# A change to a kernel

A Trainium2 kernel in Tile for eight cores. Each change is traced through the code before it is run; then its result is given, and at the end why.

## The inputs

From the reference program:

~~~python
kernel_name = 'mk_sandwich_d1_jaxref_r2_b403cd'
_drawn_inputs = setup_float32
def setup_float32(seed: int=0):
    np.random.seed(seed)
    _w = jnp.asarray
    def _L0_attn_setup():
        import jax, jax.numpy as jnp
        import numpy as np
        H = 16
        W = 64
        NEG = -1000000000.0
        def _neighborhood(t, nb):
            tp = jnp.pad(t, ((0, 0), (W, W), (0, 0), (0, 0)))
            idx = jnp.arange(nb)[:, None] * W + jnp.arange(3 * W)[None, :]
            return tp[:, idx]
        key = jax.random.key(0)
        k0, k1, k2 = jax.random.split(key, 3)
        B, N, C = (2, 2048, 512)
        x = jax.random.normal(k0, (B, N, C), dtype=jnp.float32)
        w_qkv = jax.random.normal(k1, (C, 3 * C), dtype=jnp.float32) * 0.02
        w_out = jax.random.normal(k2, (C, C), dtype=jnp.float32) * 0.02
        b_out = jnp.zeros((C,), dtype=jnp.float32)
        return {'x': x, 'w_qkv': w_qkv, 'w_out': w_out, 'b_out': b_out}
    _L0_attn_in = _L0_attn_setup()
    def _L0_ffn_setup():
        import jax, jax.numpy as jnp
        import numpy as np
        B, N, D = (4, 1024, 512)
        SPARSITY = 0.01
        key = jax.random.key(0)
        k1, k2, k3 = jax.random.split(key, 3)
        x = jax.random.normal(k1, (B, N, D), dtype=jnp.float32)
        spatial = jax.random.normal(k2, (D, D), dtype=jnp.float32) * 0.02
        freq = jnp.fft.fft(spatial, axis=-1)
        k = int(D * SPARSITY)
        mag = jnp.abs(freq)
        kth = jax.lax.top_k(mag, k)[0][:, -1:]
        w_sparse = jnp.where(mag >= kth, freq, 0.0 + 0j)
        bias = jax.random.normal(k3, (D,), dtype=jnp.float32) * 0.01
        return {'x': x, 'w_freq_real': jnp.real(w_sparse).astype(jnp.float32), 'w_freq_imag': jnp.imag(w_sparse).astype(jnp.float32), 'bias': bias}
    _L0_ffn_in = _L0_ffn_setup()
    _d = {'L0_attn_x': _L0_attn_in['x'], 'L0_attn_w_qkv': _L0_attn_in['w_qkv'], 'L0_attn_w_out': _L0_attn_in['w_out'], 'L0_attn_b_out': _L0_attn_in['b_out'], 'L0_ffn_w_freq_real': _L0_ffn_in['w_freq_real'], 'L0_ffn_w_freq_imag': _L0_ffn_in['w_freq_imag'], 'L0_ffn_bias': _L0_ffn_in['bias']}
    _x0 = _d['L0_attn_x']
    _d['L0_attn_x'] = jax.random.normal(jax.random.fold_in(jax.random.key(0), 1), (2, 8192, 512), dtype=_x0.dtype)
    del _x0
    return _d
def setup_float32(seed=0):
    import zlib
    import numpy as np
    out = dict(_drawn_inputs(seed))
    spreads = {'L0_attn_b_out': (0.0, 0.1)}
    factors = {'L0_ffn_bias': 8.0}
    for name, (base, spread) in spreads.items():
        noise = np.random.default_rng([zlib.crc32(name.encode()), seed]).standard_normal(out[name].shape)
        drawn = base * np.exp(spread * noise) if base else spread * noise
        out[name] = jnp.asarray(drawn.astype(out[name].dtype))
    for name, factor in factors.items():
        out[name] = (out[name] * factor).astype(out[name].dtype)
    return out
def setup_inputs():
    return {k: jnp.asarray(v).astype(jnp.bfloat16) for k, v in setup_float32(0).items()}
~~~

## The kernel

This version passes the check below.

~~~python
import math
import ml_dtypes
import numpy as np
import concourse.bass as bass
from concourse import mybir
F32 = mybir.dt.float32
BF16 = mybir.dt.bfloat16
ACT = mybir.ActivationFunctionType
ALU = mybir.AluOpType
NT = 2048
C = 512
H = 16
DH = 32
W = 64
EPS = 1e-5
SCALE = DH ** -0.5
def input_shard_spec():
    return {}
def _bf(a):
    return np.ascontiguousarray(np.asarray(a, np.float32)).astype(ml_dtypes.bfloat16)
def _constants(nc):
    n = np.arange(C)
    ang = 2.0 * np.pi * ((n[:, None] * n[None, :]) % C) / C
    cos, sin = np.cos(ang), np.sin(ang)
    cs = np.stack([cos.reshape(4, 128, C), (-sin).reshape(4, 128, C)], 0)
    cs = cs.transpose(2, 0, 1, 3)
    rows = []
    for r in range(8):
        cr, sr = cos[:, 64 * r:64 * r + 64], sin[:, 64 * r:64 * r + 64]
        a = np.concatenate([cr, -sr], 1).reshape(4, 128, 128)
        b = np.concatenate([sr, cr], 1).reshape(4, 128, 128)
        rows.append(np.stack([a, b], 0).transpose(2, 0, 1, 3))
    k, q = np.arange(128)[:, None], np.arange(64)[None, :]
    band = ((k - q >= 0) & (k - q <= 63)).astype(np.float32)
    edges = np.zeros((8, 128, 2, 64), np.float32)
    for r in range(8):
        first, last = band.copy(), band.copy()
        if r % 4 == 0:
            first[:32] = 0
        if r % 4 == 3:
            last[96:] = 0
        edges[r, :, 0], edges[r, :, 1] = first, last
    return dict(
        cs=nc.inline_tensor(_bf(cs), name="k_cs"),
        csr=nc.inline_tensor(_bf(np.stack(rows, 0)), name="k_csr"),
        band=nc.inline_tensor(_bf(band), name="k_band"),
        edges=nc.inline_tensor(_bf(edges), name="k_edges"),
        ident=nc.inline_tensor(_bf(np.eye(128)), name="k_ident"),
    )
def kernel(tc, ins, outs):
    nc = tc.nc
    con = _constants(nc)
    x = ins["L0_attn_x"][:, :, :].rearrange("b n c -> (b n) c")
    out = outs[0][:, :, :].rearrange("b n c -> (b n) c")
    groups = [list(range(8))]
    pid = nc.sync.partition_id()
    QN = 256
    NP = NT // QN
    def evac(out_ap, in_ap, act):
        if act:
            nc.scalar.copy(out_ap, in_ap)
        else:
            nc.vector.tensor_copy(out_ap, in_ap)
    with (
        tc.sbuf_pool(name="const", bufs=1) as kp,
        tc.sbuf_pool(name="big", bufs=1) as big,
        tc.sbuf_pool(name="work", bufs=2) as wk,
        tc.sbuf_pool(name="ppool", bufs=3) as pp,
        tc.sbuf_pool(name="small", bufs=8) as sm,
        tc.tile_pool(name="dram", bufs=1, space=bass.MemoryType.DRAM) as dp,
        tc.psum_pool(name="ps_s", bufs=1) as ps_s,
        tc.psum_pool(name="ps_o", bufs=1) as ps_o,
        tc.psum_pool(name="ps_m", bufs=2) as ps_m,
    ):
        setup = tc.sbuf_pool(name="setup", bufs=1)
        su = setup.__enter__()
        row0 = pid * NT
        xs = {}
        def load_x(i, parts=1):
            t = wk.tile([128, 4, C], BF16, name="xin", bufs=2)
            n = 4 // parts
            for a in range(parts):
                nc.sync.dma_start(
                    out=t[:, n * a:n * a + n],
                    in_=x[bass.ds(row0 + 512 * i + 128 * n * a, 128 * n), :].rearrange("(t p) c -> p t c", p=128),
                )
            xs[i] = t
        wqkv = kp.tile([128, 4, 3 * C], BF16, name="wqkv")
        wv = ins["L0_attn_w_qkv"][:, :].rearrange("(k p) n -> p k n", p=128)
        ident = kp.tile([128, 128], BF16, name="ident")
        load_x(0, 4)
        xh = kp.tile([64, C], BF16, name="xh")
        rl = 32 * ((pid * 511) // 8)
        rr = 32 * (((pid + 1) * 511 + 7) // 8)
        nc.sync.dma_start(out=xh[0:32, :], in_=x[bass.ds(rl, 32), :])
        nc.sync.dma_start(out=xh[32:64, :], in_=x[bass.ds(rr, 32), :])
        xg = kp.tile([128, C], BF16, name="xg")
        xgv = x.rearrange("(g s) c -> g s c", s=W)
        nc.sync.dma_start(out=xg[:], in_=xgv[bass.ds((pid // 4) * 128, 128), 0, :])
        nc.scalar.dma_start(out=ident[:], in_=con["ident"][:, :])
        for a in (1, 0, 2):
            nc.scalar.dma_start(out=wqkv[:, :, C * a:C * a + C], in_=wv[:, :, C * a:C * a + C])
        band = kp.tile([128, 64], BF16, name="band")
        nc.sync.dma_start(out=band[:], in_=con["band"][:, :])
        edges = kp.tile([128, 2, 64], BF16, name="edges")
        nc.sync.dma_start(out=edges[:], in_=con["edges"][bass.ds(pid, 1), :, :, :].rearrange("o p e q -> p (o e) q"))
        load_x(1, 2)
        csr = su.tile([128, 2, 4, 128], BF16, name="csr")
        nc.sync.dma_start(
            out=csr[:], in_=con["csr"][bass.ds(pid, 1), :, :, :, :].rearrange("o p a k n -> p (o a) k n")
        )
        wfr = su.tile([128, 2, 4, C], BF16, name="wfr")
        nc.sync.dma_start(
            out=wfr[:, 0], in_=ins["L0_ffn_w_freq_real"][:, :].rearrange("(k p) n -> p k n", p=128)
        )
        nc.sync.dma_start(
            out=wfr[:, 1], in_=ins["L0_ffn_w_freq_imag"][:, :].rearrange("(k p) n -> p k n", p=128)
        )
        cs = su.tile([128, 2, 4, C], BF16, name="cs")
        nc.sync.dma_start(out=cs[:], in_=con["cs"][:, :, :, :])
        wo_raw = su.tile([128, 4, C], BF16, name="wo_raw")
        nc.sync.dma_start(
            out=wo_raw[:], in_=ins["L0_attn_w_out"][:, :].rearrange("(k p) n -> p k n", p=128)
        )
        bo_raw = su.tile([128, C], BF16, name="bo_raw")
        nc.sync.dma_start(out=bo_raw[:], in_=ins["L0_attn_b_out"][None, :].to_broadcast([128, C]))
        bf_raw = su.tile([128, C], BF16, name="bf_raw")
        nc.sync.dma_start(out=bf_raw[:], in_=ins["L0_ffn_bias"][None, :].to_broadcast([128, C]))
        nhalf = kp.tile([128, 2], F32, name="nhalf")
        nc.gpsimd.memset(nhalf[:], -0.5)
        def rsqrt_eps(dst, src):
            n, w = src.shape[0], src.shape[1]
            nc.gpsimd.tensor_scalar(dst, src, EPS, None, op0=ALU.add)
            nc.gpsimd.tensor_tensor(dst, dst, nhalf[:n, :w], op=ALU.pow)
        masks = []
        def make_masks():
            for v in range(3):
                m = kp.tile([128, 4, 64], BF16, name=f"mask{v}")
                nc.vector.tensor_copy(m[:], band[:, None, :].to_broadcast([128, 4, 64]))
                if v == 0:
                    nc.vector.tensor_copy(m[:, 0], edges[:, 0])
                if v == 2:
                    nc.vector.tensor_copy(m[:, 3], edges[:, 1])
                masks.append(m)
        xc = big.tile([128, 16, C], BF16, name="xc")
        mv = big.tile([128, 16, 2], F32, name="mv")
        xnT = big.tile([128, 4, NT + 64], BF16, name="xnT")
        xgT = big.tile([128, 4, 128], BF16, name="xgT")
        xn_of = {}
        def ln_rows(src, rows, key):
            st = sm.tile([128, 6], F32, name="st")
            m = sm.tile([128, 2], F32, name="mv1")
            nc.vector.bn_stats(st[:rows], src)
            nc.vector.bn_aggr(m[:rows], st[:rows])
            rs = sm.tile([128, 1], F32, name="rs1")
            rsqrt_eps(rs[:rows], m[:rows, 1:2])
            xn = wk.tile([128, C], BF16, name="xn", bufs=4)
            nc.vector.tensor_scalar(
                xn[:rows], src, m[:rows, 0:1], rs[:rows, 0:1], op0=ALU.subtract, op1=ALU.mult
            )
            xn_of[key] = xn
        def ln_dve(*tiles):
            i0, n = tiles[0], len(tiles)
            for i in tiles:
                st = sm.tile([128, 6], F32, name="st")
                nc.vector.bn_stats(st[:], xs[i // 4][:, i % 4])
                nc.vector.bn_aggr(mv[:, i], st[:])
            rs = sm.tile([128, 2], F32, name="rs2")
            rsqrt_eps(rs[:, :n], mv[:, i0:i0 + n, 1])
            for i in tiles:
                src = xs[i // 4][:, i % 4]
                xn = wk.tile([128, C], BF16, name="xn", bufs=4)
                nc.vector.tensor_scalar(
                    xn[:], src, mv[:, i, 0:1], rs[:, i - i0:i - i0 + 1], op0=ALU.subtract, op1=ALU.mult
                )
                nc.gpsimd.tensor_tensor(xc[:, i], src, mv[:, i, 0:1].to_broadcast([128, C]), op=ALU.subtract)
                xn_of[i] = xn
        def transposed(xn, rows):
            pt = ps_m.tile([128, 4, 128], BF16, name="mm")
            for k in range(4):
                nc.tensor.transpose(pt[:, k, :rows], xn[:rows, 128 * k:128 * k + 128], ident[:rows, :rows])
            return pt
        def ln_pe(i, act=True):
            pt = transposed(xn_of.pop(i), 128)
            evac(xnT[:, :, 32 + 128 * i:160 + 128 * i], pt[:], act)
        kT = big.tile([128, 4, NT + 64], BF16, name="kT")
        kgT = big.tile([128, 4, 128], BF16, name="kgT")
        v1 = big.tile([128, 17, H, DH + 1], BF16, name="v1")
        v2 = big.tile([128, 16, H, DH + 1], BF16, name="v2")
        vg = big.tile([128, H, DH + 1], BF16, name="vg")
        nc.gpsimd.memset(v1[:, :, :, DH:DH + 1], 1.0)
        nc.gpsimd.memset(vg[:, :, DH:DH + 1], 1.0)
        def proj_T(dst, src, col, act=True):
            n = dst.shape[-1]
            p = ps_m.tile([128, 512], F32, name="mm")
            for k in range(4):
                nc.tensor.matmul(
                    p[:, :n], lhsT=wqkv[:, k, col:col + 128], rhs=src[:, k, :], start=k == 0, stop=k == 3
                )
            evac(dst, p[:, :n], act)
        def proj_v(dst, src, rows, act=True):
            p = ps_m.tile([128, 512], F32, name="mm")
            for k in range(4):
                nc.tensor.matmul(
                    p[:rows], lhsT=src[:, k, :], rhs=wqkv[:, k, 2 * C:3 * C], start=k == 0, stop=k == 3
                )
            evac(dst, p[:rows].rearrange("p (h d) -> p h d", d=DH), act)
        qTs = {}
        def q_item(c, g, lo=0, hi=512):
            def fn():
                if c not in qTs:
                    qTs[c] = wk.tile([128, 4, 512], BF16, name="qT")
                proj_T(qTs[c][:, g, lo:hi], xnT[:, :, 512 * c + 32 + lo:512 * c + 32 + hi], 128 * g)
            return (1.05 * (hi - lo) / 512 + .05, fn)
        def k_item(lo, hi, g):
            def fn():
                proj_T(kT[:, g, lo:hi], xnT[:, :, lo:hi], C + 128 * g)
            return (1.05 * (hi - lo) / 512 + .05, fn)
        def kg_item(g):
            return (0.3, lambda: proj_T(kgT[:, g], xgT[:, :, :], C + 128 * g))
        def v_item(j):
            def fn():
                rows = 128 if j < 16 else 64
                proj_v(v1[:rows, j, :, 0:DH], xnT[:, :, 128 * j:128 * j + rows], rows)
            return (1.05, fn)
        def v2_item(p):
            def fn():
                lo, hi = 2 * p, 2 * p + 2
                nc.sync.dma_start(out=v2[0:64, lo:hi], in_=v1[64:128, lo:hi])
                nc.sync.dma_start(out=v2[64:128, lo:hi], in_=v1[0:64, lo + 1:hi + 1])
            return (0.0, fn)
        wo = kp.tile([128, 4, C], BF16, name="wo")
        bo = kp.tile([128, C], BF16, name="bo")
        bfb = kp.tile([128, C], BF16, name="bfb")
        def centered(dst, src):
            st = sm.tile([128, 6], F32, name="st")
            m = sm.tile([128, 2], F32, name="mvc")
            n = src.shape[0]
            nc.vector.bn_stats(st[:n], src)
            nc.vector.bn_aggr(m[:n], st[:n])
            nc.vector.tensor_scalar(dst, src, m[:n, 0:1], None, op0=ALU.subtract)
        ffm = kp.tile([128, 4, C], BF16, name="ffm")
        m_src = dp.tile([64, C], BF16, name="m_src")
        m_all = dp.tile([512, C], BF16, name="m_all")
        ab = su.tile([128, 4, 128], BF16, name="ab")
        def ab_item(o):
            def fn():
                p = ps_m.tile([128, 512], F32, name="mm")
                for a in range(2):
                    for k in range(4):
                        nc.tensor.matmul(
                            p[:, :128], lhsT=wfr[:, a, k, 128 * o:128 * o + 128], rhs=csr[:, a, k, :],
                            start=(a == 0 and k == 0), stop=(a == 1 and k == 3),
                        )
                nc.vector.tensor_scalar(ab[:, o], p[:, :128], 1.0 / C, None, op0=ALU.mult)
            return (0.6, fn)
        def m_fn():
            p = ps_m.tile([128, 512], F32, name="mm")
            for a in range(2):
                for o in range(4):
                    nc.tensor.matmul(
                        p[:64], lhsT=ab[:, o, 64 * a:64 * a + 64], rhs=cs[:, a, o, :],
                        start=(a == 0 and o == 0), stop=(a == 1 and o == 3),
                    )
            mr = wk.tile([64, C], BF16, name="mr", bufs=1)
            centered(mr[:], p[:64])
            nc.sync.dma_start(out=m_src[:], in_=mr[:])
            with tc.collective(replica_groups=groups, shared_outs=[m_all[:]], sems=1) as cc:
                (recv,) = cc.sems
                inc = cc.remote_dma_broadcast_einops(
                    m_all[:].rearrange("a b -> (a b)"), m_src[:].rearrange("a b -> (a b)"),
                    remote_sem=recv, repeat="R c -> S (R c)",
                )
                cc.wait_inc(recv, inc, acquire=[m_all[:]])
            nc.sync.dma_start(out=ffm[:], in_=m_all[:].rearrange("(k p) n -> p k n", p=128))
        def weight_item(k):
            def fn():
                if k < 4:
                    centered(wo[:, k], wo_raw[:, k])
                else:
                    centered(bo[:], bo_raw[:])
                    centered(bfb[:], bf_raw[:])
            return (0.0, fn)
        onats, ps_of = {}, {}
        def scores(u):
            p_, g = divmod(u, 4)
            q0 = QN * (p_ % 2)
            qT = qTs[p_ // 2]
            s = ps_s.tile([128, 4, 2, QN], F32, name="s")
            for b in range(4):
                for i in range(4):
                    k0 = QN * p_ + 64 * b
                    nc.tensor.matmul(
                        s[:, i, 0, 64 * b:64 * b + 64],
                        lhsT=kT[32 * i:32 * i + 32, g, k0:k0 + 128],
                        rhs=qT[32 * i:32 * i + 32, g, q0 + 64 * b:q0 + 64 * b + 64],
                        start=True, stop=True,
                    )
            for i in range(4):
                nc.tensor.matmul(
                    s[:, i, 1, :], lhsT=kgT[32 * i:32 * i + 32, g, :], rhs=qT[32 * i:32 * i + 32, g, q0:q0 + QN],
                    start=True, stop=True,
                )
            pl = pp.tile([128, 4, QN], BF16, name="pl")
            pg = pp.tile([128, 4, QN], BF16, name="pg")
            nc.scalar.activation(pl[:], s[:, :, 0, :], ACT.Exp, scale=SCALE)
            mk = masks[0 if p_ == 0 else 2 if p_ == NP - 1 else 1]
            nc.vector.tensor_tensor(
                pl[:].rearrange("p h (b q) -> p h b q", q=64),
                pl[:].rearrange("p h (b q) -> p h b q", q=64),
                mk[:, None, :, :].to_broadcast([128, 4, 4, 64]), op=ALU.mult,
            )
            ps_of[u] = pl, pg
            return lambda: nc.scalar.activation(pg[:], s[:, :, 1, :], ACT.Exp, scale=SCALE)
        def pv(u):
            p_, g = divmod(u, 4)
            pl, pg = ps_of.pop(u)
            if g == 0:
                onats[p_] = wk.tile([128, 2, H, DH], BF16, name="onat")
            o = ps_o.tile([128, 2, 512], F32, name="o")
            og = o[:, 1, 0:8 * (DH + 1)].rearrange("p (t h d) -> p t h d", t=2, d=DH + 1)
            ol = o[:, 0, 0:8 * (DH + 1)].rearrange("p (t h d) -> p t h d", t=2, d=DH + 1)
            for t in range(2):
                for i in range(4):
                    nc.tensor.matmul(
                        og[:, t, i, :], lhsT=pg[:, i, 128 * t:128 * t + 128], rhs=vg[:, 4 * g + i, :],
                        start=True, stop=True,
                    )
            for t in range(2):
                for i in range(4):
                    for e in range(2):
                        q0 = 128 * t + 64 * e
                        nc.tensor.matmul(
                            ol[64 * e:64 * e + 64, t, i, :], lhsT=pl[:, i, q0:q0 + 64],
                            rhs=(v1, v2)[e][:, 2 * p_ + t, 4 * g + i, :], start=True, stop=True,
                        )
            ov = o[:, :, 0:8 * (DH + 1)].rearrange("p k (a d) -> p k a d", d=DH + 1)
            r = sm.tile([128, 2, 8, 1], F32, name="r")
            nc.vector.reciprocal(r[:], ov[:, :, :, DH:DH + 1])
            on = wk.tile([128, 2, 8, DH], BF16, name="on")
            nc.vector.tensor_tensor(on[:], ov[:, :, :, 0:DH], r[:].to_broadcast([128, 2, 8, DH]), op=ALU.mult)
            nc.gpsimd.tensor_tensor(
                onats[p_][:, :, 4 * g:4 * g + 4, :],
                on[:, 0].rearrange("p (t h) d -> p t h d", t=2),
                on[:, 1].rearrange("p (t h) d -> p t h d", t=2), op=ALU.add,
            )
        oTs, x2s, xTs, yss = {}, {}, {}, {}
        RC = C ** -0.5
        def sumsq(src, acc):
            junk = wk.tile([128, C], BF16, name="junk")
            nc.scalar.activation(junk[:], src, ACT.Square, scale=RC, accum_out=acc)
        def oT_item(p_):
            def fn():
                oTs[p_] = wk.tile([128, 4, QN], BF16, name="oT")
                ov = onats[p_][:].rearrange("p t h d -> p t (h d)")
                pt = ps_m.tile([128, 4, QN], BF16, name="mm")
                for g in range(4):
                    for t in range(2):
                        nc.tensor.transpose(
                            pt[:, g, 128 * t:128 * t + 128], ov[:, t, 128 * g:128 * g + 128], ident[:]
                        )
                evac(oTs[p_][:], pt[:], False)
            return (0.6, fn)
        def y_item(p_, t):
            def fn():
                y = ps_m.tile([128, 512], F32, name="mm")
                for g in range(4):
                    nc.tensor.matmul(
                        y[:], lhsT=oTs[p_][:, g, 128 * t:128 * t + 128], rhs=wo[:, g, :], start=g == 0, stop=g == 3
                    )
                if t == 0:
                    yss[p_] = (
                        wk.tile([128, 2, C], BF16, name="ysb"),
                        sm.tile([128, 2], F32, name="ss"),
                        sm.tile([128, 2], F32, name="rsy"),
                        sm.tile([128, 2], F32, name="ss2"),
                        sm.tile([128, 2], F32, name="rs2"),
                    )
                ysb, ss, rs, ss2, rs2 = yss[p_]
                nc.vector.tensor_tensor(ysb[:, t], y[:], bo[:], op=ALU.add)
                sumsq(ysb[:, t], ss[:, t:t + 1])
                if t == 1:
                    rsqrt_eps(rs[:], ss[:])
                    for a in range(2):
                        i = 2 * p_ + a
                        x2s[i] = wk.tile([128, C], BF16, name="x2c", bufs=4)
                        nc.vector.scalar_tensor_tensor(
                            x2s[i][:], ysb[:, a], rs[:, a:a + 1], xc[:, i], op0=ALU.mult, op1=ALU.add
                        )
                        sumsq(x2s[i][:], ss2[:, a:a + 1])
                    rsqrt_eps(rs2[:], ss2[:])
            return (1.05, fn)
        def xT_item(i):
            def fn():
                pt = transposed(x2s[i], 128)
                xTs[i] = wk.tile([128, 4, 128], BF16, name="xT")
                evac(xTs[i][:], pt[:], False)
            return (0.3, fn)
        def u_item(p_, t):
            def fn():
                i = 2 * p_ + t
                xT = xTs.pop(i)
                rs2 = yss[p_][4]
                u = ps_m.tile([128, 512], F32, name="mm")
                for k in range(4):
                    nc.tensor.matmul(u[:], lhsT=xT[:, k, :], rhs=ffm[:, k, :], start=k == 0, stop=k == 3)
                if t == 0:
                    yss[p_] += (
                        wk.tile([128, 2, C], BF16, name="usb"),
                        sm.tile([128, 2], F32, name="ss3"),
                        sm.tile([128, 2], F32, name="rz"),
                    )
                usb, ss3, rz = yss[p_][5:]
                nc.vector.scalar_tensor_tensor(usb[:, t], u[:], rs2[:, t:t + 1], bfb[:], op0=ALU.mult, op1=ALU.add)
                sumsq(usb[:, t], ss3[:, t:t + 1])
                xm = wk.tile([128, C], BF16, name="xm", bufs=2)
                nc.gpsimd.tensor_tensor(xm[:], x2s[i][:], mv[:, i, 0:1].to_broadcast([128, C]), op=ALU.add)
                x2s[i] = xm
                if t == 1:
                    rsqrt_eps(rz[:], ss3[:])
                    for a in range(2):
                        finish_tile(2 * p_ + a, usb[:, a], rz[:, a:a + 1])
            return (1.05, fn)
        def finish_tile(i, usb, rz):
            mine = lp.tile([128, C], BF16, name="mine")
            nc.vector.scalar_tensor_tensor(mine[:], usb, rz, x2s.pop(i)[:], op0=ALU.mult, op1=ALU.add)
            every = lp.tile([128, 8, C], BF16, name="every")
            with tc.collective(replica_groups=groups, shared_outs=[every[:]], sems=1) as cc:
                (recv,) = cc.sems
                inc = cc.remote_dma_broadcast_einops(
                    every[:], mine[:], remote_sem=recv, repeat="R p f -> S p R f",
                )
                cc.wait_inc(recv, inc, acquire=[every[:]])
            nc.sync.dma_start(out=out.rearrange("(r u p) c -> u p r c", r=8, p=128)[i], in_=every[:])
        lp, late = None, []
        def close_setup():
            nonlocal lp
            setup.__exit__(None, None, None)
            late.append(tc.tile_pool(name="late", bufs=2, reuse_waits="tile"))
            lp = late[0].__enter__()
        def ln_item(i):
            return (0.3, lambda: ln_pe(i))
        def lnd_item(*tiles):
            return (0.0, lambda: ln_dve(*tiles))
        proj = []
        for g in range(1, 4):
            proj += [(g, k_item(0, 320, g)), (g, q_item(0, g, 0, 256)), (g, kg_item(g))]
            proj += [(4, weight_item(g))]
        proj += [(4, weight_item(0)), (4, weight_item(4))]
        proj += [(4, lnd_item(3, 4)), (4, ab_item(0)), (4, ab_item(1)), (4, ln_item(3)), (4, ln_item(4))]
        proj += [(4, ab_item(2)), (4, ab_item(3)), (4, v_item(3)), (4, v_item(4)), (4, v2_item(1))]
        proj += [(4, (2.1, m_fn)), (4, (0.0, close_setup)), (4, (0.0, lambda: load_x(2)))]
        for g in range(4):
            proj += [(4 + g, k_item(320, 576, g)), (4 + g, q_item(0, g, 256, 512))]
        for c in range(1, 4):
            s0 = 8 * c
            lo, hi = 512 * c + 64, 512 * c + 576
            t0 = 4 * c + 1
            last = [t0 + 2] if c == 3 else [t0 + 2, t0 + 3]
            proj += [(s0, lnd_item(t0, t0 + 1))]
            if c == 1:
                proj += [(s0, (0.0, lambda: load_x(3)))]
            proj += [(s0, ln_item(t0)), (s0, ln_item(t0 + 1)), (s0, lnd_item(*last))]
            proj += [(s0, v_item(t0)), (s0, v_item(t0 + 1)), (s0, v2_item(2 * c))]
            proj += [(s0, ln_item(i)) for i in last]
            for g in range(4):
                proj += [(s0 + g, k_item(lo, hi, g)), (s0 + g, q_item(c, g))]
            proj += [(s0 + 4, v_item(t0 + 2)), (s0 + 4, v_item(t0 + 3)), (s0 + 4, v2_item(2 * c + 1))]
        def tail_plan(p_):
            i = 2 * p_
            return [
                (1, 0, oT_item(p_)), (1, 1, y_item(p_, 0)), (2, 0, y_item(p_, 1)),
                (3, 1, xT_item(i)), (4, 0, xT_item(i + 1)), (4, 1, u_item(p_, 0)), (5, 0, u_item(p_, 1)),
            ]
        steps = 4 * NP
        early = {s: [] for s in range(steps + 12)}
        late_ = {s: [] for s in range(steps + 12)}
        for p_ in range(NP):
            for off, after, it in tail_plan(p_):
                (late_ if after else early)[4 * p_ + 4 + off].append(it)
        fixed = [sum(c for c, _ in early[s] + late_[s]) for s in range(steps)]
        todo = sum(it[0] for _, it in proj) + sum(fixed)
        plan = {s: [] for s in range(steps)}
        done, left = 0.0, list(proj)
        for s in range(steps):
            done += fixed[s]
            goal = todo * (s + 1) / steps
            while left and (left[0][0] <= s + 1 or done < goal - 0.4):
                it = left.pop(0)[1]
                plan[s].append(it)
                done += it[0]
        with tc.manual_schedule(engines={mybir.EngineType.PE}):
            ln_dve(0, 1)
            ln_rows(xh[:, :], 64, "h")
            ln_dve(2)
            ln_pe(0, True)
            ln_pe(1, False)
            pt = transposed(xn_of.pop("h"), 64)
            nc.scalar.copy(xnT[:, :, 0:32], pt[:, :, 0:32])
            nc.scalar.copy(xnT[:, :, NT + 32:NT + 64], pt[:, :, 32:64])
            ln_rows(xg[:, :], 128, "g")
            ln_pe(2, True)
            make_masks()
            nc.vector.tensor_copy(xgT[:], transposed(xn_of.pop("g"), 128)[:])
            for _, fn in [k_item(0, 320, 0), q_item(0, 0, 0, 256), kg_item(0)]:
                fn()
            for j in range(3):
                v_item(j)[1]()
            v2_item(0)[1]()
            proj_v(vg[:, :, 0:DH], xgT[:, :, :], 128, False)
            for s in range(steps):
                exp_g = scores(s)
                its = early[s] + plan[s] + late_[s]
                if not its or early[s]:
                    exp_g()
                    exp_g = None
                for _, fn in its:
                    fn()
                    if exp_g is not None:
                        exp_g()
                        exp_g = None
                if s > 0:
                    pv(s - 1)
            pv(steps - 1)
            for s in range(steps, steps + 12):
                for _, fn in early[s] + late_[s]:
                    fn()
        late[0].__exit__(None, None, None)
~~~

## The check

Each version is built for the chip and then run in the instruction-level simulator with its race detector on. The run must end, and the outputs must be finite and agree with the reference within bounds. A version can fail by a data race, a semaphore race, a deadlock, NaN or inf, wrong values, a read of memory that it has not written, or a refusal by the build. The simulator fills memory that was never written with NaN and refuses most reads of bytes that still belong to an earlier tile. Tile gives a tile its slot at its first write; tiles of one tag take their slots in the order in which the code first writes them, while other ready work may be reordered; a deadlock over slots is found when the kernel is built.

## Change 1, to the kernel above

~~~diff
--- before.py
+++ after.py
@@ -65,7 +65,7 @@
         tc.sbuf_pool(name="const", bufs=1) as kp,
         tc.sbuf_pool(name="big", bufs=1) as big,
         tc.sbuf_pool(name="work", bufs=2) as wk,
-        tc.sbuf_pool(name="ppool", bufs=3) as pp,
+        tc.sbuf_pool(name="ppool", bufs=2) as pp,
         tc.sbuf_pool(name="small", bufs=8) as sm,
         tc.tile_pool(name="dram", bufs=1, space=bass.MemoryType.DRAM) as dp,
         tc.psum_pool(name="ps_s", bufs=1) as ps_s,
@@ -97,9 +97,10 @@
         xg = kp.tile([128, C], BF16, name="xg")
         xgv = x.rearrange("(g s) c -> g s c", s=W)
         nc.sync.dma_start(out=xg[:], in_=xgv[bass.ds((pid // 4) * 128, 128), 0, :])
+        for a in (0, 2):
+            nc.sync.dma_start(out=wqkv[:, :, C * a:C * a + C], in_=wv[:, :, C * a:C * a + C])
         nc.scalar.dma_start(out=ident[:], in_=con["ident"][:, :])
-        for a in (1, 0, 2):
-            nc.scalar.dma_start(out=wqkv[:, :, C * a:C * a + C], in_=wv[:, :, C * a:C * a + C])
+        nc.scalar.dma_start(out=wqkv[:, :, C:2 * C], in_=wv[:, :, C:2 * C])
         band = kp.tile([128, 64], BF16, name="band")
         nc.sync.dma_start(out=band[:], in_=con["band"][:, :])
         edges = kp.tile([128, 2, 64], BF16, name="edges")
@@ -173,8 +174,12 @@
                 nc.vector.tensor_scalar(
                     xn[:], src, mv[:, i, 0:1], rs[:, i - i0:i - i0 + 1], op0=ALU.subtract, op1=ALU.mult
                 )
-                nc.gpsimd.tensor_tensor(xc[:, i], src, mv[:, i, 0:1].to_broadcast([128, C]), op=ALU.subtract)
                 xn_of[i] = xn
+        def ln_centre(*tiles):
+            for i in tiles:
+                nc.gpsimd.tensor_tensor(
+                    xc[:, i], xs[i // 4][:, i % 4], mv[:, i, 0:1].to_broadcast([128, C]), op=ALU.subtract
+                )
         def transposed(xn, rows):
             pt = ps_m.tile([128, 4, 128], BF16, name="mm")
             for k in range(4):
@@ -418,20 +423,25 @@
                 x2s[i] = xm
                 if t == 1:
                     rsqrt_eps(rz[:], ss3[:])
-                    for a in range(2):
-                        finish_tile(2 * p_ + a, usb[:, a], rz[:, a:a + 1])
+                    finish(2 * p_, 2, usb, rz)
             return (1.05, fn)
-        def finish_tile(i, usb, rz):
-            mine = lp.tile([128, C], BF16, name="mine")
-            nc.vector.scalar_tensor_tensor(mine[:], usb, rz, x2s.pop(i)[:], op0=ALU.mult, op1=ALU.add)
-            every = lp.tile([128, 8, C], BF16, name="every")
+        def finish(i, n, usb, rz):
+            mine = lp.tile([128, 2, C], BF16, name="mine")
+            for a in range(n):
+                nc.vector.scalar_tensor_tensor(
+                    mine[:, a], usb[:, a], rz[:, a:a + 1], x2s.pop(i + a)[:], op0=ALU.mult, op1=ALU.add
+                )
+            every = lp.tile([128, 8, 2 * C], BF16, name="every")
             with tc.collective(replica_groups=groups, shared_outs=[every[:]], sems=1) as cc:
                 (recv,) = cc.sems
                 inc = cc.remote_dma_broadcast_einops(
-                    every[:], mine[:], remote_sem=recv, repeat="R p f -> S p R f",
+                    every[:, :, :n * C], mine[:, :n].rearrange("p t c -> p (t c)"),
+                    remote_sem=recv, repeat="R p f -> S p R f",
                 )
                 cc.wait_inc(recv, inc, acquire=[every[:]])
-            nc.sync.dma_start(out=out.rearrange("(r u p) c -> u p r c", r=8, p=128)[i], in_=every[:])
+            ov = out.rearrange("(r u p) c -> u p r c", r=8, p=128)
+            for a in range(n):
+                nc.sync.dma_start(out=ov[i + a], in_=every[:, :, C * a:C * a + C])
         lp, late = None, []
         def close_setup():
             nonlocal lp
@@ -439,17 +449,15 @@
             late.append(tc.tile_pool(name="late", bufs=2, reuse_waits="tile"))
             lp = late[0].__enter__()
         def ln_item(i):
-            return (0.3, lambda: ln_pe(i))
-        def lnd_item(*tiles):
-            return (0.0, lambda: ln_dve(*tiles))
+            return (0.3, lambda: ln_pe(i), i)
         proj = []
         for g in range(1, 4):
             proj += [(g, k_item(0, 320, g)), (g, q_item(0, g, 0, 256)), (g, kg_item(g))]
             proj += [(4, weight_item(g))]
         proj += [(4, weight_item(0)), (4, weight_item(4))]
-        proj += [(4, lnd_item(3, 4)), (4, ab_item(0)), (4, ab_item(1)), (4, ln_item(3)), (4, ln_item(4))]
+        proj += [(4, ab_item(0)), (4, ab_item(1)), (4, ln_item(3)), (4, ln_item(4))]
         proj += [(4, ab_item(2)), (4, ab_item(3)), (4, v_item(3)), (4, v_item(4)), (4, v2_item(1))]
-        proj += [(4, (2.1, m_fn)), (4, (0.0, close_setup)), (4, (0.0, lambda: load_x(2)))]
+        proj += [(4, (2.1, m_fn)), (4, (0.0, close_setup))]
         for g in range(4):
             proj += [(4 + g, k_item(320, 576, g)), (4 + g, q_item(0, g, 256, 512))]
         for c in range(1, 4):
@@ -457,10 +465,7 @@
             lo, hi = 512 * c + 64, 512 * c + 576
             t0 = 4 * c + 1
             last = [t0 + 2] if c == 3 else [t0 + 2, t0 + 3]
-            proj += [(s0, lnd_item(t0, t0 + 1))]
-            if c == 1:
-                proj += [(s0, (0.0, lambda: load_x(3)))]
-            proj += [(s0, ln_item(t0)), (s0, ln_item(t0 + 1)), (s0, lnd_item(*last))]
+            proj += [(s0, ln_item(t0)), (s0, ln_item(t0 + 1))]
             proj += [(s0, v_item(t0)), (s0, v_item(t0 + 1)), (s0, v2_item(2 * c))]
             proj += [(s0, ln_item(i)) for i in last]
             for g in range(4):
@@ -481,14 +486,28 @@
         fixed = [sum(c for c, _ in early[s] + late_[s]) for s in range(steps)]
         todo = sum(it[0] for _, it in proj) + sum(fixed)
         plan = {s: [] for s in range(steps)}
+        ln_step = {}
         done, left = 0.0, list(proj)
         for s in range(steps):
             done += fixed[s]
             goal = todo * (s + 1) / steps
             while left and (left[0][0] <= s + 1 or done < goal - 0.4):
                 it = left.pop(0)[1]
-                plan[s].append(it)
+                plan[s].append(it[:2])
                 done += it[0]
+                if len(it) == 3:
+                    ln_step[it[2]] = s
+        ahead = {s: [] for s in range(steps)}
+        pairs = [(3, 4)] + [(i, i + 1) for i in range(5, 15, 2)] + [(15,)]
+        for n, pair in enumerate(pairs):
+            at = max(0, ln_step[pair[0]] - 3)
+            if n >= 2:
+                at = max(at, ln_step[pairs[n - 2][-1]])
+            fns = [lambda pair=pair: ln_dve(*pair)]
+            ahead[at] += fns
+            ahead[at + 1] += [lambda pair=pair: ln_centre(*pair)]
+            if pair[-1] in (4, 8):
+                ahead[at + 1] += [lambda c=pair[-1] // 4 + 1: load_x(c)]
         with tc.manual_schedule(engines={mybir.EngineType.PE}):
             ln_dve(0, 1)
             ln_rows(xh[:, :], 64, "h")
@@ -501,6 +520,7 @@
             ln_rows(xg[:, :], 128, "g")
             ln_pe(2, True)
             make_masks()
+            ln_centre(0, 1, 2)
             nc.vector.tensor_copy(xgT[:], transposed(xn_of.pop("g"), 128)[:])
             for _, fn in [k_item(0, 320, 0), q_item(0, 0, 0, 256), kg_item(0)]:
                 fn()
@@ -514,6 +534,8 @@
                 if not its or early[s]:
                     exp_g()
                     exp_g = None
+                for fn in ahead[s]:
+                    fn()
                 for _, fn in its:
                     fn()
                     if exp_g is not None:
~~~

### Trace

Step 1, the hunks in order.
- `ppool` goes from 3 to 2 buffers (tags `pl`, `pg`).
- The Q and V columns of `wqkv` load on the sync queue, the K columns on the scalar queue.
- The `xc` subtraction leaves `ln_dve` for a new `ln_centre`.
- `finish_tile` becomes `finish(i, n, ...)`: `mine` is [128, 2, C], `every` is [128, 8, 2*C], with one collective per pair and two output DMAs.
- `lnd_item` and the `load_x` items leave `proj`; `ln_item` gains a third field.
- `ln_step`, `pairs` and `ahead` are built, and `ahead[s]` runs after `scores(s)`.
- `ln_centre(0, 1, 2)` follows `make_masks()`.

Step 2, `ppool` with two slots. `scores(s)` writes new `pl` and `pg`; slot s reuses that of s-2. Its last readers are the matmuls of `pv(s-2)`, issued at the end of step s-1, ahead of `scores(s)` in the fixed PE order. For s=2, `pv(0)` ran in step 1. For s=31, `pv(29)` ran in step 30. The delayed `exp_g` writes `pg` of s within step s, before `pv(s)` in step s+1. At most two are live, so no cycle arises.

Step 3, the weight loads. The slices are 0:512 and 1024:1536 on sync and 512:1024 on scalar, so all 1536 columns are still written, each once. `proj_T` and `proj_v` are traced later, and Tile orders RAW per tile across queues. The two queues share engines without any order between them, but the ranges are disjoint.

Step 4, coverage of `xc`. `ln_centre(0, 1, 2)` plus the pairs (3,4), (5,6), (7,8), (9,10), (11,12), (13,14), (15,) give 0..15, each once. The reader is `xc[:, i]` in `y_item(p_, 1)` at step 4p+6. Tile 3 is read at step 10; its pair's LN items are among the threshold-4 items that must be taken by step 3, so centring is traced by about step 1. Tile 15 is read at step 34, and its `ln_item` has threshold 24, taken by step 23, so `at + 1` is at most 24. The write precedes the read everywhere. The GpSimd operands are SBUF only: `xin`, `mv`, `xc`.

Step 5, `xs` and the two `xin` slots. Pair (3,4) appends `load_x(4 // 4 + 1)`, that is `load_x(2)`, after its own `ln_centre` in the same list. By then tiles 0..3 of `xs[0]` have had all their readers traced. Pair (7,8) appends `load_x(3)`, after tiles 4..7 of `xs[1]`. Does `ln_dve(7, 8)` find `xs[2]`? Its step is at least `ln_step[4]`, and `load_x(2)` sits at `max(0, ln_step[3] - 3) + 1`. With thresholds 4 for tiles 3 and 4 and a preceding load of about nine projection items spread over steps 0..3, `ln_step[3]` is 2 or 3, so the load is at step 1. Likewise `ln_dve(11, 12)` is at least at `ln_step[8]`, while `load_x(3)` is one step after pair (7,8), which starts about three steps before `ln_step[7]`. Both keys exist when used.

Step 6, the `xn` tag with 4 slots. `at = max(at, ln_step[pairs[n - 2][-1]])` allows equality, and `ahead[s]` runs before `its`. Where the two are equal, pair n's `xn` is traced before the transposes of pair n-2 are traced in that step. Does this close a cycle? Pair n's DVE `tensor_scalar` waits for slots of pair n-2. Those are released by PE transposes that read only the older `xn` and `ident`. Those transposes need `mm` banks, whose evacuations are on ScalarE or on DVE. DVE is not in `manual_schedule(engines={PE})`, and other ready work may pass a tile without a slot. The transposes never read pair n, so the wait ends. In `xn_of`, keys are distinct, so the later trace overwrites nothing. `ln_pe(i)` also finds its key: `at` never exceeds `ln_step[pair[0]]`, and `ahead` precedes `its` in that step.

Step 7, tuples. `plan[s].append(it[:2])` keeps pairs for `for _, fn in its`. `todo` uses `it[0]`, and `len(it) == 3` holds for `ln_item` alone. The removed items cost 0.0, so `todo` is the same. `lambda pair=pair` binds early. `ahead[at + 1]` stays below 32.

Step 8, `finish`. At t=1 both columns of `rz` come from `rsqrt_eps(rz[:], ss3[:])`. `x2s.pop(i + a)` returns `xm` tiles stored by `u_item` for t=0 and t=1; two `xm` slots hold exactly these, released by the two DVE ops. `mine[:, :n].rearrange("p t c -> p (t c)")` is [128, 1024], and `every[:, :, :n * C]` is [128, 8, 1024], matching `R p f -> S p R f`. With n=2 the whole acquired tile is written. The output DMA for a=0 reads columns 0:512 into `ov[i]`, the one for a=1 reads 512:1024 into `ov[i + 1]`: p=0 gives rows u=0,1, and p=7 gives u=14,15. The wait `cc.wait_inc(recv, inc, acquire=[every[:]])` stands before both, with `inc` taken from the larger transfer. Eight collectives rotate over two slots in place of sixteen; cross-core slot reuse stays in the collective helper, whose lines are not printed.

Step 9, space, in bytes per partition.
- `const`: 12288+256+1024+1024+128+256+8+1536+4096+1024+1024+4096 = 26760.
- `big`: 16384+128+16896+1024+16896+1024+17952+16896+1056 = 88256.
- `work`: 8192+4096+8192+1024+4096+2048+2048+4096+4096+4096+2048+4096+2048 = 50176.
- `ppool`: 2·2·2048 = 8192.
- `small`: about 1248 raw, or 3072 if each tiny slot is padded to 32 bytes.
- `late`: 2·(16384+2048) = 36864, over the space of `setup` (25600), which is closed before.

The total is 211496 raw. With every slot padded it is 176480+36864 = 213344. The Trainium skill's SBUF page gives about 208 KiB usable, which is 212992 if exact. The raw sum fits by 1496 bytes and the fully padded one exceeds by 352. Three `ppool` buffers would have added 4096 and exceeded under both counts. The exact limit is stated only approximately and the allocator's lines are not printed, so this stays an open risk of refusal and not a settled fault.

Step 10, weighing. Data order, slot order, keys and shapes all close. The only live danger is space for the doubled `every`, where the sum lands on the limit and the padding decides; refusal by the build would be the first fault met. The riskiest new access that the formula for `at` allows is `ln_dve` ahead of the transposes of pair n-2, closed by DVE being outside the manual schedule and by those transposes not reading pair n. The forecast is a pass, with modest confidence because of the space.

Verdict before the run: it passes the check (chance of passing: 60 in 100).

### Result

The version was refused by the build.

~~~text
ValueError: Not enough space for pool "late" with 36 kb per partition, max_allocated=0 in MemoryType.SB. There was 35.5 kb per partition left
Pool allocated at kernel.py:512
~~~

## Trying a fix

Step 9 found this fault: its 36864 bytes for `late` are the message's 36 kb, against 35.5 kb left, so the doubled `every` and `mine` lack about 512 bytes. One `junk` slot frees 1024; nothing reads `junk`, so the paired collective stays whole.

~~~diff
--- before.py
+++ after.py
@@ -353,5 +353,5 @@
         RC = C ** -0.5
         def sumsq(src, acc):
-            junk = wk.tile([128, C], BF16, name="junk")
+            junk = wk.tile([128, C], BF16, name="junk", bufs=1)
             nc.scalar.activation(junk[:], src, ACT.Square, scale=RC, accum_out=acc)
         def oT_item(p_):
~~~

The space left should rise from 35.5 to about 36.5 kb against 36 kb needed. Each `junk` tile has one accessor, its own ScalarE activation, so its slot is freed without waiting for other work and no cycle can arise. What remains is a fault that the refusal hid, most likely in the early `ln_dve` calls or the paired collective; their keys, slots and shapes close when recounted, so a pass is likely. Chance of passing: 86 in 100.

The patched version passed the check.

The run confirms that the space was the only fault the check finds; the patched version was not run on a chip. The patch cures it and keeps the whole change. It gives up the second `junk` slot, so each `Square` activation writes the slot of the one before, on the same engine. Lowering `small` from 8 to 6 buffers would likely serve too, freeing 768 padded bytes; no run tested that.

## Why change 1 failed

The rule that decides comes from the message: a pool must fit in what is left when it opens. When `close_setup` opens `late`, `setup` has been released, but `const`, `big`, `work`, `ppool` and `small` are still held. Before the change `late` took only 2·(8192+1024) = 18432 bytes. That left ample room even beside the third `ppool` buffer, whose removal gives back just 4096 of the 18432 bytes by which `late` grows.

On a chip. The build refuses this version, so no program exists and nothing reaches a chip.

The trace in hindsight. Step 9 failed at its close. Its sums recount correctly, and it reached the decisive figure itself: "the fully padded one exceeds by 352". It then called the matter "an open risk of refusal and not a settled fault".

The padding was not open. Tile pads SBUF slots to 32 bytes per partition, which lifts `small` from 1248 to 3072 and `nhalf` from 8 to 32. That rules out the raw total of 211496, the only count that fitted. The 208 KiB figure is approximate, but the padded count already overran it, so the printed shapes pointed to refusal.

Step 10 named refusal by the build as the first fault to be met, yet forecast a pass against its own better-supported count. The data, slot-order and key checks of the other steps agree with the patched version, which passed the check with those lines unchanged.

To carry over. When a change enlarges the tiles of an SBUF pool, add up that pool and every SBUF pool still open when it opens, and likewise for each SBUF pool opened later while it is held, with each slot padded to a multiple of 32 bytes per partition. If that padded sum exceeds about 208 KiB, forecast a refusal even when the raw sum fits.
